# A change to a kernel

A Trainium2 kernel in raw Bass. Each change is traced through the code before it is run; then its result is given, and at the end why.

## The inputs

From the reference program:

~~~python
kernel_name = 'mk_xattn_ffn_d1_seqx_r4_ab06d1'
~~~

The reference program's inputs, by name, type and shape:

~~~text
x: float32 [4, 1024, 256]
ctx_1024: float32 [4, 64, 256]
mask_Bx1xSxS2_ik1: int32 [4, 1, 1024, 64]
L0_xattn_Wq: float32 [256, 256]
L0_xattn_bq: float32 [256]
L0_xattn_Wk: float32 [256, 16]
L0_xattn_bk: float32 [16]
L0_xattn_Wv: float32 [256, 16]
L0_xattn_bv: float32 [16]
L0_xattn_Wo: float32 [256, 256]
L0_xattn_bo: float32 [256]
L0_ffn_mix_kernel: float32 [3, 256]
L0_ffn_W1: float32 [9, 256, 64]
L0_ffn_b1: float32 [9, 64]
L0_ffn_W2: float32 [9, 64, 256]
L0_ffn_b2: float32 [9, 256]
L0_ffn_Wo1: float32 [256, 64]
L0_ffn_bo1: float32 [64]
L0_ffn_Wo2: float32 [64, 9]
L0_ffn_bo2: float32 [9]
L0_ffn_gamma: float32 [256]
L0_ffn_beta: float32 [256]
~~~

## The kernel

This version passes the check below. Parts that the changes do not touch are left out, as marked.

~~~python
from contextlib import ExitStack
import numpy as np
import concourse.bass as bass
from concourse import mybir
F32 = mybir.dt.float32
F32R = mybir.dt.float32r
BF16 = mybir.dt.bfloat16
I32 = mybir.dt.int32
ALU = mybir.AluOpType
ACT = mybir.ActivationFunctionType
AX = mybir.AxisListType
P = 128
B, S, D = 4, 1024, 256
SK = 64
H, DK = 16, 16
NPATH, DM = 9, 64
CH = 512
NJ = S // CH
NT = CH // P
KD = D // P
NQ = 4
NPAIR = H // 2
NM = 5
EPS = 1e-5
MASKED = -float(2.0 ** 100)
C_ID = 0
C_D4 = C_ID + P
C_IDK = C_D4 + 4 * SK
C_SEL = C_IDK + 4 * SK
C_E = C_SEL + NQ * 4 * SK
# ... lines 31 to 33 left out
C_N = C_IO + NPATH
# ... lines 35 to 52 left out
def layer_program(nc, x, ctx, mask, Wq, bq, Wk, bk, Wv, bv, Wo, bo, mixk, W1, b1, W2, b2,
                  Wo1, bo1, Wo2, bo2, gamma, beta, consts, out):
    with ExitStack() as stack:
        def sb(name, shape, dt=F32):
            return stack.enter_context(nc.sbuf_tensor(name, shape, dt))
        def sem(name):
            return stack.enter_context(nc.semaphore(name))
        stack.enter_context(nc.allow_non_contiguous_dma("biases, one value per partition"))
        cst = sb("cst", [P, C_N])
        ident_b = sb("ident_b", [P, P], BF16)
# ... lines 63 to 65 left out
        wo = sb("wo", [P, KD, D])
        wo2 = sb("wo2", [P, NPATH])
        wk = sb("wk", [P, KD, DK])
        wk8 = sb("wk8", [P, KD, P])
        wv = sb("wv", [P, KD, DK])
        bqs = sb("bqs", [P, KD])
        bks = sb("bks", [P, 1])
        bvs = sb("bvs", [P, DK])
        bos, gms, bts = sb("bos", [P, D]), sb("gms", [P, D]), sb("bts", [P, D])
        b1s = sb("b1s", [P, NM])
        bo2s = sb("bo2s", [P, NPATH])
        mks = sb("mks", [P, 3, KD])
        unused = sb("unused", [P, 4])
        halfneg = sb("halfneg", [P, NT])
        khi = sb("khi", [P, B, SK], F32R)
        klo = sb("klo", [P, B, SK])
        krep = sb("krep", [P, B, SK])
        vall = sb("vall", [P, B, DK])
        kmh = sb("kmh", [P, 2, 4 * SK], F32R)
        kml = sb("kml", [P, 2, 4 * SK], F32R)
        kms = sb("kms", [P, NQ, 4 * SK], F32R)
# ... lines 87 to 96 left out
        ln3 = ln_buffers("3")
# ... lines 98 to 100 left out
        ql = sb("ql", [P, NQ, CH], F32R)
# ... lines 102 to 104 left out
        ctx_in = e[0:SK, 0:2, :].rearrange("p a (b d) -> p (a b) d", d=D)
        ctxT = e[:, 2:4, :].rearrange("p c (b a s) -> p c b a s", b=B, a=2)
# ... lines 107 to 110 left out
        x2T = sb("x2T", [P, KD, S + 2])
        xm = sb("xm", [P, KD, CH])
        xmh, xml = sb("xmh", [P, KD, S], F32R), sb("xml", [P, KD, S], F32R)
        hs = sb("hs", [P, NM, CH])
        h4s = sb("h4s", [P, CH])
        hmh, hml = sb("hmh", [P, NM, CH], F32R), sb("hml", [P, NM, CH], F32R)
        wq32 = h4s[:, :].rearrange("p (c n) -> p c n", c=KD)
        hs_flat = hs[:, :, :].rearrange("p m t -> p (m t)")
        w1_32 = hs_flat[:, 0:KD * NM * P].rearrange("p (c n) -> p c n", c=KD)
        w2_32 = hs_flat[:, KD * NM * P:KD * NM * P + NM * D].rearrange("p (m n) -> p m n", m=NM)
        thT = sb("thT", [P, CH])
        nmT = thT[0:32, :]
        gs = sb("gs", [P, NT, NPATH])
        gmax = sb("gmax", [P, NT])
        cand = sb("cand", [P, NT, NPATH])
        gidx = sb("gidx", [P, NT])
        oh = sb("oh", [P, NT, NPATH + 1], BF16)
        x1b = sb("x1b", [P, NT, D])
        xh2f = sb("xh2f", [P, NT, D])
        y = sb("y", [P, NT, D])
# ... lines 131 to 140 stand in the diff
        s_setup_pe, s_setup_v = sem("setup_products"), sem("setup_copies")
        s_km = sem("score_operands_built")
        s_ln1s, s_ln1h, s_ln1p = sem("ln1_stats"), sem("ln1_halves"), sem("ln1_var_parts")
        s_ln1v, s_ln1r, s_ln1b, s_ln1 = sem("ln1_var"), sem("ln1_rstd"), sem("ln1_bias"), sem("ln1_done")
        s_ln2s, s_ln2h, s_ln2p = sem("ln2_stats"), sem("ln2_halves"), sem("ln2_var_parts")
        s_ln2v, s_ln2r, s_ln2 = sem("ln2_var"), sem("ln2_rstd"), sem("ln2_done")
        s_ln3s, s_ln3h, s_ln3p = sem("ln3_stats"), sem("ln3_halves"), sem("ln3_var_parts")
        s_ln3v, s_ln3r, s_ln3 = sem("ln3_var"), sem("ln3_rstd"), sem("ln3_done")
        s_mb, s_xb = sem("mask_bias"), sem("x_plus_bo")
        s_mTp, s_mT = sem("maskT_in_psum"), sem("maskT_copied")
        s_mrow = sem("mask_rows_placed")
        s_xTp, s_xTh, s_xTl = sem("xT_in_psum"), sem("xT_hi"), sem("xT_lo")
        s_qp, s_qh, s_ql = sem("q_in_psum"), sem("q_hi"), sem("q_lo")
        s_sn, s_mx = sem("scores_for_max"), sem("max_taken")
        s_nmh, s_nm = sem("negmax_hi"), sem("negmax_split")
        s_nTp, s_nT, s_nrow = sem("negmaxT_in_psum"), sem("negmaxT_copied"), sem("negmax_rows_placed")
        s_st, s_e = sem("scoresT_in_psum"), sem("exp_done")
        s_o, s_dn, s_osb = sem("pv_in_psum"), sem("denominators_in_psum"), sem("pv_copied")
        s_rd, s_bc, s_oT = sem("denominators_inverted"), sem("inverse_spread"), sem("attn_normalised")
        s_wo, s_x1 = sem("wo_in_psum"), sem("x1_done")
        s_x2p, s_x2T = sem("x2T_in_psum"), sem("x2T_copied")
        s_mix1, s_mix2, s_xm = sem("mix_one_term"), sem("mix_two_terms"), sem("mixed")
        s_xmh, s_xml = sem("mixed_hi"), sem("mixed_lo")
        s_f, s_fa, s_fv = sem("ffn_slot_filled"), sem("ffn_slot_read_by_act"), sem("ffn_slot_read_by_dve")
        s_g1, s_g2, s_g3, s_g4, s_oh = sem("gate_scores"), sem("gate_max"), sem("gate_cand"), sem("gate_index"), sem("onehot")
        s_res, s_x1b, s_yg, s_yo = sem("ffn_residual"), sem("x1_plus_beta"), sem("times_gamma"), sem("out_ready")
        s_xh2f, s_sel, s_hh, s_hl = sem("xh2_kept"), sem("path_selected"), sem("selected_hi"), sem("selected_lo")
        s_out = [sem(f"out_stored{j}") for j in range(NJ)]
        def at(b, per_row, n):
            return b * per_row + n
# ... lines 171 to 173 left out
        def halves(par):
            return (slice(0, 64), slice(64, 128)) if par == 0 else (slice(64, 128), slice(0, 64))
        def row_broadcast(vec, n, parts=P):
            return vec.rearrange("(o n) -> o n", o=1).broadcast_to([parts, n])
        USES = ["h4", "h0", "h1", "gate", "h2", "h3", "rep0", "rep1", "rep2", "rep3", "rep4", "w2a", "w2b"]
        NU = len(USES)
        BY_ACT = [u in ("h4", "h0", "h1", "h2", "h3") for u in USES]
        NFA, NFV = sum(BY_ACT), NU - sum(BY_ACT)
# ... lines 182 to 184 left out
        def reads_before(n, by_act):
            return sum(BY_ACT[i % NU] == by_act for i in range(n))
        block = stack.enter_context(nc.Block())
        @block.sync
# ... lines 189 to 223 stand in the diff
                for par in range(2):
                    _, mrow = halves(par)
                    for q in (par, par + 2):
                        sp.dma_start(qh[mrow, q, :].bitcast(F32), mT[mrow, :]).then_inc(s_mrow, 16)
            def place_maxima(b, j):
                sp.wait_ge(s_nT, at(b, NJ, j + 1))
                for par in range(2):
                    r0 = halves(par)[1].start
                    for q in (par, par + 2):
                        sp.dma_start(ql[r0:r0 + 32, q, :].bitcast(F32), nmT).then_inc(s_nrow, 16)
# ... lines 234 to 239 left out
            def store(b, j):
                sp.wait_ge(s_yo, 1 + at(b, NJ, j + 1))
                sp.dma_start(outr[:, b, j], y[:, :, :]).then_inc(s_out[j], 16)
# ... lines 243 to 258 left out
            row(B - 1, True, False)
            for j in range(NJ):
                store(B - 1, j)
            for j in range(NJ):
                sp.wait_ge(s_out[j], 16 * B + (16 if j == NJ - 1 else 0))
        @block.tensor
        def _(pe):
            def two_pass(out_, lhs, rhs):
                for i in range(2):
                    for k in range(KD):
                        nc.tensor.matmul(out_, lhs[i](k), rhs(k), start=(i == 0 and k == 0), stop=False)
            def third_pass(out_, lhs, rhs):
# ... lines 271 to 293 stand in the diff
                for k in range(NT):
                    mm = nc.tensor.transpose(ps_b[:, k * P:(k + 1) * P], mb[:, k, :, :], ident_b[:, :])
                mm.then_inc(s_mTp, 1)
                pe.wait_ge(s_ln1, at(b, NJ, j + 1))
                pe.wait_ge(s_nT, at(b, NJ, j))
                for c in range(KD):
                    if later:
                        pe.wait_ge(s_x2T, at(b, NJ * KD, (j - 2) * KD + c + 1))
                    for k in range(NT):
                        mm = nc.tensor.transpose(ps[:, c, k * P:(k + 1) * P], xh1[:, k, c * P:(c + 1) * P], ident)
                    mm.then_inc(s_xTp, 1)
            def wq(b, j):
                pe.wait_ge(s_xTl, at(b, NJ, j + 1))
                for m in range(KD):
                    ms = slice(m * P, (m + 1) * P)
                    two_pass(ps[:, m, :], (lambda k: wqh[:, k, ms], lambda k: wql[:, k, ms]), lambda k: xTh[:, k, :])
                    third_pass(ps[:, m, :], lambda k: wqh[:, k, ms], lambda k: xTl[:, k, :]).then_inc(s_qp, 1)
            def scores_for_max(b, j, k):
                if k == 0:
                    pe.wait_ge(s_qh, at(b, NJ, j + 1))
                    pe.wait_ge(s_mrow, at(b, 16 * NJ * NQ, (j + 1) * NQ * 16))
# ... lines 315 to 321 left out
                for q in range(NQ):
                    bank = 2 + 2 * (k % 2) + q // 2
                    mm = nc.tensor.matmul(ps[:, bank, (q % 2) * 256:(q % 2 + 1) * 256],
# ... lines 325 to 327 left out
            def negmax_transposed(b, j):
# ... lines 329 to 331 left out
                for k in range(NT):
                    mm = nc.tensor.transpose(ps[0:32, 0, k * P:(k + 1) * P], nm[:, k, :].bitcast(F32), ident)
# ... lines 334 to 348 left out
            def pv(b, j, front, f):
# ... lines 350 to 356 left out
                for half in range(2):
                    pe.wait_ge(s_e, at(b, NJ * 4, j * 4 + 2 * half + 2))
                    for p in range(4):
                        mm = nc.tensor.matmul(ps[32 * p:32 * p + 32, o + half, :], vd[:, :], e[:, 4 * half + p, :],
                                              start=True, stop=True)
                mm.then_inc(s_o, 1)
                for p in range(NPAIR):
                    for k in range(NT):
                        mm = nc.tensor.matmul(ps[32 * k:32 * k + 32, 2, 0:P], cst[:, C_E + 32 * p:C_E + 32 * p + 32],
                                              e[:, p, k * P:(k + 1) * P], start=(p == 0), stop=(p == NPAIR - 1))
                mm.then_inc(s_dn, 1)
            def spread(b, j):
                pe.wait_ge(s_rd, at(b, NJ, j + 1))
                for c in range(KD):
                    for k in range(NT):
                        w = C_BC + (c * NT + k) * P
                        mm = nc.tensor.matmul(ps[:, 4 + c, k * P:(k + 1) * P], cst[:, w:w + P], rD[:, :],
                                              start=True, stop=True)
                mm.then_inc(s_bc, 1)
            def project_out(b, j, tiles, front):
# ... lines 377 to 381 left out
                for k in tiles:
                    for c in range(KD):
                        mm = nc.tensor.matmul(ps[:, k // 2, (k % 2) * D:(k % 2 + 1) * D], osb[:, c, k * P:(k + 1) * P],
# ... lines 385 to 412 left out
            def gate(b, j):
                o = take_slot(b, j, "gate")
                pe.wait_ge(s_fa, at(b, NJ * NFA, j * NFA + 1))
                for k in range(NT):
                    mm = nc.tensor.matmul(o[:, k * NPATH:(k + 1) * NPATH], thT[DM:, k * P:(k + 1) * P],
                                          wo2[DM:, :], start=True, stop=True)
                mm.then_inc(s_f, 1)
            def rep(b, j, m):
# ... lines 421 to 423 left out
                for k in range(NT):
                    ks = slice(k * P, (k + 1) * P)
                    for a in range(2):
                        p = 2 * m + a
                        if p < NPATH:
                            sel = oh[:, k, p:p + 1].broadcast_to([P, DM])
                            mm = nc.tensor.matmul(o[a * DM:(a + 1) * DM, ks], sel, ident_b[:, :], start=True, stop=True)
                        else:
                            mm = nc.tensor.matmul(o[DM:DM + NPATH, ks], oh[:, k, 0:NPATH], ident_b[:, :],
                                                  start=True, stop=True)
                mm.then_inc(s_f, 1)
            def w2_product(b, j, i):
                o = take_slot(b, j, ("w2a", "w2b")[i])
                pe.wait_ge(s_hh, at(b, NJ * NM, (j + 1) * NM))
                for k in (2 * i, 2 * i + 1):
                    ks, n = slice(k * P, (k + 1) * P), 0
                    for h, w in ((hmh, w2h), (hmh, w2l), (hml, w2h)):
                        for m in range(NM):
# ... lines 442 to 445 left out
                            mm = nc.tensor.matmul(o[:, (k % 2) * D:(k % 2 + 1) * D], h[0:r, m, ks], w[0:r, m, :],
                                                  start=(n == 1), stop=(n == 3 * NM))
                mm.then_inc(s_f, 1)
            def step(n, front, f, after):
# ... lines 450 to 489 left out
                    negmax_transposed(*front)
                if f:
                    w2_product(*f, 1)
                if n:
# ... lines 494 to 504 stand in the diff
            for done in (s_w1h, s_w1l, s_w2h, s_w2l):
                pe.wait_ge(done, 1)
            with pe.Fori(1, B - 1) as r:
                step((r, 0), (r, 1), (r - 1, 0), (r + 1, 0))
                step((r, 1), (r + 1, 0), (r - 1, 1), (r + 1, 1))
            step((B - 1, 0), (B - 1, 1), (B - 2, 0), None)
            step((B - 1, 1), None, (B - 2, 1), None)
            step(None, None, (B - 1, 0), None)
# ... lines 513 to 519 stand in the diff
                nc.scalar.activation(w1h[:, :, :], w1_32, ACT.Copy).then_inc(s_w1h, 1)
                nc.scalar.activation(w2h[:, 0:4, :], w2_32[:, 0:4, :], ACT.Copy)
                r = DM + NPATH
                nc.scalar.activation(w2h[0:r, 4, :], w2_32[0:r, 4, :], ACT.Copy).then_inc(s_w2h, 1)
            def copies_t1(b, j):
                act.wait_ge(s_mTp, at(b, NJ, j + 1))
                act.wait_ge(s_mrow, at(b, 16 * NJ * NQ, j * NQ * 16))
                nc.scalar.activation(mT[:, :], ps_b, ACT.Copy).then_inc(s_mT, 1)
                act.wait_ge(s_qp, at(b, NJ * KD, j * KD))
                for c in range(KD):
                    act.wait_ge(s_xTp, at(b, NJ * KD, j * KD + c + 1))
                    nc.scalar.activation(xTh[:, c, :], ps[:, c, :], ACT.Copy).then_inc(s_xTh, 1)
            def q_hi(b, j):
                act.wait_ge(s_st, at(b, NJ * NPAIR, j * NPAIR))
                for m in range(KD):
                    act.wait_ge(s_qp, at(b, NJ * KD, j * KD + m + 1))
                    for par in range(2):
                        r, _ = halves(par)
# ... lines 538 to 566 left out
            def mixed_hi(b, j):
                for c in range(KD):
                    act.wait_ge(s_xm, at(b, NJ * KD, j * KD + c + 1))
                    nc.scalar.activation(xmh[:, c, j * CH:(j + 1) * CH], xm[:, c, :], ACT.Copy).then_inc(s_xmh, 1)
            def hidden(b, j, m):
                n, bank = slot(j, f"h{m}")
                act.wait_ge(s_f, at(b, NJ * NU, n + 1))
                if m == 4:
                    act.wait_ge(s_hl, 1 + at(b, NJ * NM, j * NM))
                    nc.scalar.activation(hs[0:DM, 4, :], ps[0:DM, bank, :], ACT.Identity, bias=b1s[0:DM, 4:5])
                    nc.scalar.activation(thT[DM:, :], ps[DM:, bank, :], ACT.Tanh, bias=b1s[DM:, 4:5]).then_inc(s_fa, 1)
                else:
                    nc.scalar.activation(hs[:, m, :], ps[:, bank, :], ACT.Identity, bias=b1s[:, m:m + 1]).then_inc(s_fa, 1)
            def keep_xh2(b, j):
                act.wait_ge(s_yg, 1 + at(b, NJ, j))
                nc.scalar.activation(xh2f[:, :, :], xh2[:, j], ACT.Copy).then_inc(s_xh2f, 1)
            def selected_hi(b, j, m):
                act.wait_ge(s_fv, 1 + at(b, NJ * NFV, j * NFV + m + 2))
                if m < 4:
                    nc.scalar.activation(hmh[:, m, :], hs[:, m, :], ACT.Copy).then_inc(s_hh, 1)
                else:
                    r = DM + NPATH
                    nc.scalar.activation(hmh[0:r, 4, :], h4s[0:r, :], ACT.Copy).then_inc(s_hh, 1)
# ... lines 590 to 596 stand in the diff
                if f:
# ... lines 598 to 604 stand in the diff
                if f:
                    hidden(*f, 2)
                    hidden(*f, 3)
                    keep_xh2(*f)
                if after:
                    layernorm1_apply(*after)
# ... lines 611 to 620 stand in the diff
            copies_t1(0, 0)
            step(None, (0, 0), None, (0, 1))
            step((0, 0), (0, 1), None, (1, 0))
            split_ffn_weights()
# ... lines 625 to 628 left out
            with act.Fori(1, B - 1) as r:
                step((r, 0), (r, 1), (r - 1, 0), (r + 1, 0))
                step((r, 1), (r + 1, 0), (r - 1, 1), (r + 1, 1))
            step((B - 1, 0), (B - 1, 1), (B - 2, 0), None)
            step((B - 1, 1), None, (B - 2, 1), None)
            step(None, None, (B - 1, 0), None)
            step(None, None, (B - 1, 1), None)
# ... lines 636 to 673 stand in the diff
            def ffn_weights_lo():
                dve.wait_ge(s_w1h, 1)
                v.tensor_tensor(w1l[:, :, :], w1_32, w1h[:, :, :].bitcast(F32), ALU.subtract).then_inc(s_w1l, 1)
                dve.wait_ge(s_w2h, 1)
                v.tensor_tensor(w2l[:, 0:4, :], w2_32[:, 0:4, :], w2h[:, 0:4, :].bitcast(F32), ALU.subtract)
                r = DM + NPATH
                v.tensor_tensor(w2l[0:r, 4, :], w2_32[0:r, 4, :], w2h[0:r, 4, :].bitcast(F32),
# ... lines 681 to 693 stand in the diff
                v.tensor_scalar(mu[:, :], su[:, :, 1], 0.5 * sign, None, ALU.mult)
                v.tensor_scalar(va[:, :], su[:, :, 2], 1.0 / D, EPS, ALU.mult, ALU.add)
                v.scalar_tensor_tensor(out=vb[:, :], in0=dm[:, :], scalar=0.25, in1=dm[:, :],
# ... lines 697 to 702 stand in the diff
                    a = v.tensor_scalar(dst(k), src(k), ln[3][:, k:k + 1], ln[7][:, k:k + 1], ALU.subtract, ALU.mult)
                a.then_inc(s_done, 1)
            def layernorm1_stats(b, j):
                c = at(b, NJ, j + 1)
                dve.wait_ge(s_x[j], at(b, 16, 16))
                stats(lambda k: xin[:, j, k, :], ln1, (s_ln1s, s_ln1h, s_ln1p, s_ln1v), c, -1.0)
                dve.wait_ge(s_m[j], at(b, 16, 16))
                dve.wait_ge(s_mTp, at(b, NJ, j))
                v.tensor_scalar(mb[:, :, :, :], min_[:, j].rearrange("p k (a s) -> p k a s", a=1).broadcast_to([P, NT, 2, SK]),
                                0, MASKED, ALU.is_equal, ALU.mult).then_inc(s_mb, 1)
# ... lines 713 to 718 left out
            def q_lo(b, j):
                dve.wait_ge(s_qh, at(b, NJ, j + 1))
                for m in range(KD):
                    for par in range(2):
                        r, _ = halves(par)
# ... lines 724 to 758 left out
            def mix(b, j):
                dve.wait_ge(s_x2T, at(b, NJ * KD, NJ * KD))
                for c in range(KD):
                    n = at(b, NJ * KD, j * KD + c + 1)
                    t = j * CH
                    if j > 0:
                        dve.wait_ge(s_xml, at(b, NJ * KD, (j - 1) * KD + c + 1))
                        dve.wait_ge(s_xmh, at(b, NJ * KD, (j - 1) * KD + c + 1))
                    v.tensor_scalar(xm[:, c, :], x2T[:, c, t:t + CH], mks[:, 0, c:c + 1], None, ALU.mult).then_inc(s_mix1, 1)
                    dve.wait_ge(s_mix1, n)
                    v.scalar_tensor_tensor(out=xm[:, c, :], in0=x2T[:, c, t + 1:t + 1 + CH], scalar=mks[:, 1, c:c + 1],
                                           in1=xm[:, c, :], op0=ALU.mult, op1=ALU.add).then_inc(s_mix2, 1)
                    dve.wait_ge(s_mix2, n)
                    v.scalar_tensor_tensor(out=xm[:, c, :], in0=x2T[:, c, t + 2:t + 2 + CH], scalar=mks[:, 2, c:c + 1],
                                           in1=xm[:, c, :], op0=ALU.mult, op1=ALU.add).then_inc(s_xm, 1)
            def mixed_lo(b, j):
                for c in range(KD):
                    dve.wait_ge(s_xmh, at(b, NJ * KD, j * KD + c + 1))
                    js = slice(j * CH, (j + 1) * CH)
                    v.tensor_tensor(xml[:, c, js], xm[:, c, :], xmh[:, c, js].bitcast(F32), ALU.subtract).then_inc(s_xml, 1)
            def argmax(b, j):
# ... lines 780 to 782 left out
                v.tensor_tensor(gs[:, :, :], ps[:, bank, 0:NT * NPATH].rearrange("p (k n) -> p k n", n=NPATH),
                                bo2s[:, :].rearrange("p (k n) -> p k n", k=1).broadcast_to([P, NT, NPATH]),
                                ALU.add).then_inc(s_fv, 1)
                dve.wait_ge(s_fv, 1 + at(b, NJ * NFV, j * NFV + 1))
                v.tensor_reduce(gmax[:, :], gs[:, :, :], AX.X, ALU.max).then_inc(s_g2, 1)
                dve.wait_ge(s_g2, c)
                iota = cst[:, C_IO:C_IO + NPATH].rearrange("p (k n) -> p k n", k=1).broadcast_to([P, NT, NPATH])
                def per_tile(t):
                    return t[:, :].rearrange("p (k n) -> p k n", n=1).broadcast_to([P, NT, NPATH])
                v.tensor_tensor(cand[:, :, :], gs[:, :, :], per_tile(gmax), ALU.is_ge).then_inc(s_g3, 1)
                dve.wait_ge(s_g3, at(b, 2 * NJ, 2 * j + 1))
                v.tensor_tensor(gs[:, :, :], cand[:, :, :], iota, ALU.mult).then_inc(s_g3, 1)
                dve.wait_ge(s_g3, at(b, 2 * NJ, 2 * j + 2))
# ... lines 796 to 808 stand in the diff
                for i, u in enumerate(("w2a", "w2b")):
                    n, bank = slot(j, u)
# ... lines 811 to 869 stand in the diff
            step((0, 1), (1, 0), None, (1, 1))
            with dve.Fori(1, B - 1) as r:
                step((r, 0), (r, 1), (r - 1, 0), (r + 1, 0))
                step((r, 1), (r + 1, 0), (r - 1, 1), (r + 1, 1))
            step((B - 1, 0), (B - 1, 1), (B - 2, 0), None)
# ... lines 875 to 890 stand in the diff
                    k = src[rows, bass.ds(b, 1), :]
                    return k.broadcast_to([64, 4, SK])
                def d4(rows):
                    return cst[rows, C_D4:C_D4 + 256].rearrange("p (h s) -> p h s", h=4)
                def to(dst, rows, i):
                    return dst[rows, i, :].rearrange("p (h s) -> p h s", h=4)
                for par in range(2):
                    r, _ = halves(par)
                    g.tensor_tensor(to(kmh, r, par), keys(khi[:, :, :].bitcast(F32), r), d4(r), ALU.mult)
                    g.tensor_tensor(to(kml, r, par), keys(klo, r), d4(r), ALU.mult)
                    for q in (par, par + 2):
                        a = g.tensor_tensor(to(kms, r, q), keys(khi[:, :, :].bitcast(F32), r), d4(r), ALU.mult)
                    a.then_inc(s_km, 1)
                    pool.wait_ge(s_km, at(b, 3, par + 1))
            def value_operand(b):
                pool.wait_ge(s_dn, at(b, NJ, 0))
                g.tensor_tensor(vd[:, :].rearrange("p (h d) -> p h d", h=2), vall[:, bass.ds(b, 1), :].broadcast_to([P, 2, DK]),
                                cst[:, C_VM:C_VM + 32].rearrange("p (h d) -> p h d", h=2), ALU.mult).then_inc(s_km, 1)
            def rstd(ln, s_v, s_r, c):
                pool.wait_ge(s_v, c)
                g.tensor_tensor(ln[7][:, :], ln[6][:, :], halfneg[:, :], ALU.pow).then_inc(s_r, 1)
# ... lines 912 to 926 left out
            def mixed_lo(b, j):
                for c in range(KD):
                    pool.wait_ge(s_xmh, at(b, NJ * KD, j * KD + c + 1))
                    js = slice(j * CH, (j + 1) * CH)
                    g.tensor_tensor(xml[:, c, js], xm[:, c, :], xmh[:, c, js].bitcast(F32), ALU.subtract).then_inc(s_xml, 1)
            def finish(b, j):
                c = at(b, NJ, j + 1)
                pool.wait_ge(s_ln3, c)
                if j == 0:
                    pool.wait_ge(s_out[1], at(b, 16, 16))
                else:
                    pool.wait_ge(s_out[0], at(b, 16, 16))
                g.tensor_tensor(y[:, :, :], xh2f[:, :, :], gms[:, :].rearrange("p (k d) -> p k d", k=1).broadcast_to([P, NT, D]),
                                ALU.mult).then_inc(s_yg, 1)
                pool.wait_ge(s_yg, 1 + c)
                pool.wait_ge(s_x1b, c)
                g.tensor_tensor(y[:, :, :], y[:, :, :], x1b[:, :, :], ALU.add).then_inc(s_yo, 1)
            def selected_lo(b, j, m):
                pool.wait_ge(s_hh, at(b, NJ * NM, j * NM + m + 1))
                r = P if m < 4 else DM + NPATH
                src = hs[:, m, :] if m < 4 else h4s[0:r, :]
                g.tensor_tensor(hml[0:r, m, :], src, hmh[0:r, m, :].bitcast(F32), ALU.subtract).then_inc(s_hl, 1)
            def step(n, front, f, after):
                if f:
                    add_beta(*f)
                if n:
# ... lines 953 to 975 stand in the diff
            step((0, 1), (1, 0), None, (1, 1))
            with pool.Fori(1, B - 1) as r:
                step((r, 0), (r, 1), (r - 1, 0), (r + 1, 0))
                step((r, 1), (r + 1, 0), (r - 1, 1), (r + 1, 1))
            step((B - 1, 0), (B - 1, 1), (B - 2, 0), None)
# ... lines 981 to 988 stand in the diff
def kernel(**inputs):
    from concourse import bacc
    from concourse.bass_utils import run_bass_kernel_spmd
# ... lines 992 to 997 left out
    out = nc.dram_tensor("out_0", (B, S, D), F32, kind="ExternalOutput").ap()
# ... lines 999 to 1001 left out
~~~

## The check

Each version is built for the chip and then run in the instruction-level simulator with its race detector on. The run must end, and the outputs must be finite and agree with the reference within bounds. A version can fail by a data race, a semaphore race, a deadlock, NaN or inf, wrong values, a read of memory that it has not written, or a refusal by the build. The simulator fills memory that was never written with NaN and refuses most reads of bytes that still belong to an earlier tile.

## Change 1, to the kernel above

~~~diff
--- before.py
+++ after.py
@@ -131,10 +131,11 @@
         ps = stack.enter_context(nc.psum_tensor("ps", [P, 8, CH], F32))
         ident = cst[:, C_ID:C_ID + P]
         ps_b = ps[:, 2, 0:CH // 2].bitcast(BF16)
-        s_cst, s_wa, s_wf = sem("consts_loaded"), sem("attn_weights_loaded"), sem("ffn_weights_loaded")
+        s_cst, s_wk, s_wq = sem("consts_loaded"), sem("context_and_its_weights_loaded"), sem("wq_loaded")
+        s_wo_in, s_wf = sem("wo_loaded"), sem("ffn_weights_loaded")
         s_x = [sem(f"x_loaded{j}") for j in range(NJ)]
         s_m = [sem(f"mask_loaded{j}") for j in range(NJ)]
-        s_init = sem("memsets_done")
+        s_init, s_kc = sem("memsets_done"), sem("constant_rows_placed")
         s_wqh, s_wql, s_w1h, s_w1l = sem("wq_hi"), sem("wq_lo"), sem("w1_hi"), sem("w1_lo")
         s_w2h, s_w2l, s_ones = sem("w2_hi"), sem("w2_lo"), sem("b2_selector_ones")
         s_id = sem("identity_in_bf16")
@@ -189,35 +190,13 @@
         def _(sp):
             def load(dst, src, s):
                 sp.dma_start(dst, src).then_inc(s, 16)
-            load(cst[:, :], consts, s_cst)
+            load(ident, consts[:, C_ID:C_ID + P], s_cst)
             load(xin[:, 0], xr[:, 0, 0], s_x[0])
             load(min_[:, 0], mr[:, 0, 0], s_m[0])
-            load(ctx_in, ctx.rearrange("b s d -> s b d"), s_wa)
-            load(wk[:, :, :], Wk.rearrange("(c p) n -> p c n", p=P), s_wa)
-            load(wv[:, :, :], Wv.rearrange("(c p) n -> p c n", p=P), s_wa)
-            load(wq32, Wq.rearrange("(c p) n -> p c n", p=P), s_wa)
-            load(bqs[:, :], bq.rearrange("(c p) -> p c", p=P), s_wa)
-            for h in range(P // DK):
-                load(bks[h * DK:(h + 1) * DK, :], bk.rearrange("(p o) -> p o", o=1), s_wa)
-            load(bvs[:, :], row_broadcast(bv, DK), s_wa)
-            load(bos[:, :], row_broadcast(bo, D), s_wa)
-            load(wo[:, :, :], Wo.rearrange("(c p) n -> p c n", p=P), s_wa)
+            load(cst[:, C_D4:C_E], consts[:, C_D4:C_E], s_cst)
             load(xin[:, 1], xr[:, 0, 1], s_x[1])
             load(min_[:, 1], mr[:, 0, 1], s_m[1])
-            for p in range(NPATH):
-                load(w1_32[:, :, p * DM:(p + 1) * DM], W1[p].rearrange("(c p) m -> p c m", p=P), s_wf)
-            load(w1_32[:, :, NPATH * DM:], Wo1.rearrange("(c p) m -> p c m", p=P), s_wf)
-            load(w2_32[:, 0:4, :], W2[0:8].rearrange("(t a) m d -> (a m) t d", a=2), s_wf)
-            load(w2_32[0:DM, 4, :], W2[8], s_wf)
-            load(w2_32[DM:DM + NPATH, 4, :], b2, s_wf)
-            load(wo2[DM:, :], Wo2, s_wf)
-            load(b1s[:, 0:4], b1[0:8].rearrange("(t a) m -> (a m) t", a=2), s_wf)
-            load(b1s[0:DM, 4:5], b1[8].rearrange("(m o) -> m o", o=1), s_wf)
-            load(b1s[DM:, 4:5], bo1.rearrange("(m o) -> m o", o=1), s_wf)
-            load(bo2s[:, :], row_broadcast(bo2, NPATH), s_wf)
-            load(mks[:, :, :], mixk.rearrange("t (c p) -> p t c", p=P), s_wf)
-            load(gms[:, :], row_broadcast(gamma, D), s_wf)
-            load(bts[:, :], row_broadcast(beta, D), s_wf)
+            load(cst[:, C_E:], consts[:, C_E:], s_cst)
             def place_mask(b, j):
                 sp.wait_ge(s_st, at(b, NJ * NPAIR, j * NPAIR))
                 sp.wait_ge(s_mT, at(b, NJ, j + 1))
@@ -271,23 +250,25 @@
                 for k in range(KD):
                     mm = nc.tensor.matmul(out_, lhs(k), rhs(k), start=False, stop=(k == KD - 1))
                 return mm
-            pe.wait_ge(s_cst, 16)
-            pe.wait_ge(s_wa, 16 * WA_LOADS)
-            for b in range(B):
+            def context_transposed():
+                pe.wait_ge(s_cst, 16)
+                pe.wait_ge(s_wk, 16 * WK_LOADS)
+                for b in range(B):
+                    for k in range(KD):
+                        i = (k * B + b) * SK
+                        mm = nc.tensor.transpose(ps[:, 3, i:i + SK], ctx_in[:, b, k * P:(k + 1) * P], ident[0:SK, 0:SK])
+                mm.then_inc(s_setup_pe, 1)
+            def keys_values():
+                pe.wait_ge(s_setup_v, 2)
                 for k in range(KD):
-                    i = (k * B + b) * SK
-                    mm = nc.tensor.transpose(ps[:, 0, i:i + SK], ctx_in[:, b, k * P:(k + 1) * P], ident[0:SK, 0:SK])
-            mm.then_inc(s_setup_pe, 1)
-            pe.wait_ge(s_setup_v, 2)
-            for k in range(KD):
-                mm = nc.tensor.matmul(ps[:, 1, 0:B * SK].rearrange("p (b s) -> p b s", b=B), wk8[:, k, :],
-                                      ctxT[:, k, :, 0, :], start=(k == 0), stop=(k == KD - 1))
-            mm.then_inc(s_setup_pe, 1)
-            for b in range(B):
-                for k in range(KD):
-                    mm = nc.tensor.matmul(ps[:, 2, b * DK:(b + 1) * DK], ctxT[:, k, b, :, :], wv[:, k, :],
-                                          start=(k == 0), stop=(k == KD - 1))
-            mm.then_inc(s_setup_pe, 1)
+                    mm = nc.tensor.matmul(ps[:, 4, 0:B * SK].rearrange("p (b s) -> p b s", b=B), wk8[:, k, :],
+                                          ctxT[:, k, :, 0, :], start=(k == 0), stop=(k == KD - 1))
+                mm.then_inc(s_setup_pe, 1)
+                for b in range(B):
+                    for k in range(KD):
+                        mm = nc.tensor.matmul(ps[:, 5, b * DK:(b + 1) * DK], ctxT[:, k, b, :, :], wv[:, k, :],
+                                              start=(k == 0), stop=(k == KD - 1))
+                mm.then_inc(s_setup_pe, 1)
             def t1(b, j, later=True):
                 pe.wait_ge(s_mb, at(b, NJ, j + 1))
                 pe.wait_ge(s_mx, at(b, NJ * NT, j * NT))
@@ -494,11 +475,15 @@
                     t2(*n, front)
                 if after:
                     t1(*after, bool(n))
+            context_transposed()
             pe.wait_ge(s_id, 1)
+            t1(0, 0, False)
+            keys_values()
             pe.wait_ge(s_wqh, 1)
             pe.wait_ge(s_wql, 1)
             pe.wait_ge(s_setup_v, 5)
-            t1(0, 0, False)
+            pe.wait_ge(s_cst, 48)
+            pe.wait_ge(s_wo_in, 32)
             step(None, (0, 0), None, (0, 1))
             step((0, 0), (0, 1), None, (1, 0))
             step((0, 1), (1, 0), None, (1, 1))
@@ -513,7 +498,33 @@
             step(None, None, (B - 1, 1), None)
         @block.scalar
         def _(act):
-            act.wait_ge(s_wa, 16 * WA_LOADS)
+            def load(dst, src, s):
+                act.dma_start(dst, src).then_inc(s, 16)
+            load(ctx_in, ctx.rearrange("b s d -> s b d"), s_wk)
+            load(wk[:, :, :], Wk.rearrange("(c p) n -> p c n", p=P), s_wk)
+            load(wq32, Wq.rearrange("(c p) n -> p c n", p=P), s_wq)
+            load(wv[:, :, :], Wv.rearrange("(c p) n -> p c n", p=P), s_wk)
+            load(bks[:, :], bk.rearrange("(h p o) -> h p o", h=1, o=1).broadcast_to([P // DK, DK, 1]), s_wk)
+            load(bvs[:, :], row_broadcast(bv, DK), s_wk)
+            load(bqs[:, :], bq.rearrange("(c p) -> p c", p=P), s_wq)
+            load(bos[:, :], row_broadcast(bo, D), s_wo_in)
+            load(wo[:, :, :], Wo.rearrange("(c p) n -> p c n", p=P), s_wo_in)
+            for c in range(KD):
+                load(w1_32[:, c, 0:NPATH * DM].rearrange("p (n m) -> p n m", n=NPATH),
+                     W1[:, c * P:(c + 1) * P, :].rearrange("n p m -> p n m"), s_wf)
+            load(w1_32[:, :, NPATH * DM:], Wo1.rearrange("(c p) m -> p c m", p=P), s_wf)
+            load(w2_32[:, 0:4, :], W2[0:8].rearrange("(t a) m d -> (a m) t d", a=2), s_wf)
+            load(w2_32[0:DM, 4, :], W2[8], s_wf)
+            load(w2_32[DM:DM + NPATH, 4, :], b2, s_wf)
+            load(wo2[DM:, :], Wo2, s_wf)
+            load(b1s[:, 0:4], b1[0:8].rearrange("(t a) m -> (a m) t", a=2), s_wf)
+            load(b1s[0:DM, 4:5], b1[8].rearrange("(m o) -> m o", o=1), s_wf)
+            load(b1s[DM:, 4:5], bo1.rearrange("(m o) -> m o", o=1), s_wf)
+            load(bo2s[:, :], row_broadcast(bo2, NPATH), s_wf)
+            load(mks[:, :, :], mixk.rearrange("t (c p) -> p t c", p=P), s_wf)
+            load(gms[:, :], row_broadcast(gamma, D), s_wf)
+            load(bts[:, :], row_broadcast(beta, D), s_wf)
+            act.wait_ge(s_wq, 32)
             nc.scalar.activation(wqh[:, :, :], wq32, ACT.Copy).then_inc(s_wqh, 1)
             def split_ffn_weights():
                 act.wait_ge(s_wf, 16 * WF_LOADS)
@@ -590,7 +601,7 @@
             def step(n, front, f, after):
                 if n:
                     softmax_exp(*n)
-                if f and f[1] == 0:
+                if f and f[1] == 0 and n:
                     mixed_hi(*f)
                 if front:
                     q_hi(*front)
@@ -598,7 +609,7 @@
                     hidden(*f, 4)
                     hidden(*f, 0)
                     hidden(*f, 1)
-                if f and f[1] == 0:
+                if f and f[1] == 0 and n:
                     mixed_hi(f[0], 1)
                 if n:
                     pv_copy(*n, f)
@@ -611,10 +622,14 @@
                 if f:
                     for m in range(NM):
                         selected_hi(*f, m)
+                if f and f[1] == 0 and not n:
+                    mixed_hi(f[0], 1)
                 if front:
                     maxima(*front)
                 if n:
                     copy_t2(*n)
+                if n and not front:
+                    mixed_hi(n[0], 0)
                 if after:
                     copies_t1(*after)
             layernorm1_apply(0, 0)
@@ -636,38 +651,39 @@
         @block.vector
         def _(dve):
             v = nc.vector
-            dve.wait_ge(s_cst, 16)
-            v.tensor_copy(ident_b[:, :], ident).then_inc(s_id, 1)
-            v.memset(kml[:, :, :].bitcast(F32), 0.0).then_inc(s_fv, 1)
-            v.memset(ql[:, :, :].bitcast(F32), 0.0)
-            v.memset(x2T[:, :, 0:1], 0.0)
-            v.memset(x2T[:, :, S + 1:S + 2], 0.0)
-            v.memset(oh[:, :, :], 0.0)
-            for q in range(NQ):
-                _, m = halves(q % 2)
-                v.tensor_copy(kms[m, q, :], cst[m, C_SEL + q * 256:C_SEL + (q + 1) * 256])
-            for par in range(2):
-                _, m = halves(par)
-                a = v.tensor_copy(kmh[m, par, :], cst[m, C_IDK:C_IDK + 256])
-            a.then_inc(s_init, 1)
-            dve.wait_ge(s_wa, 16 * WA_LOADS)
-            v.tensor_copy(wk8[:, :, :].rearrange("p c (h d) -> p c h d", h=8),
-                          wk[:, :, :].rearrange("p c (h d) -> p c h d", h=1).broadcast_to([P, KD, 8, DK])).then_inc(s_setup_v, 1)
-            dve.wait_ge(s_setup_pe, 1)
-            for a in range(2):
-                ins = v.tensor_copy(ctxT[:, :, :, a, :], ps[:, 0, :].rearrange("p (c b s) -> p c b s", c=KD, b=B))
-            ins.then_inc(s_setup_v, 1)
-            dve.wait_ge(s_setup_pe, 2)
-            v.tensor_scalar(krep[:, :, :], ps[:, 1, 0:B * SK].rearrange("p (b s) -> p b s", b=B), bks[:, 0:1],
-                            float(DK) ** -0.5, ALU.add, ALU.mult).then_inc(s_setup_v, 1)
-            dve.wait_ge(s_setup_v, 3)
-            v.tensor_copy(khi[:, :, :], krep[:, :, :]).then_inc(s_setup_v, 1)
-            dve.wait_ge(s_setup_pe, 3)
-            dve.wait_ge(s_setup_v, 4)
-            v.tensor_tensor(klo[:, :, :], krep[:, :, :], khi[:, :, :].bitcast(F32), ALU.subtract)
-            v.tensor_tensor(vall[:, :, :], ps[:, 2, 0:B * DK].rearrange("p (b d) -> p b d", b=B),
-                            bvs[:, :].rearrange("p (b d) -> p b d", b=1).broadcast_to([P, B, DK]),
-                            ALU.add).then_inc(s_setup_v, 1)
+            def memsets():
+                v.memset(x2T[:, :, 0:1], 0.0).then_inc(s_fv, 1)
+                v.memset(x2T[:, :, S + 1:S + 2], 0.0)
+                v.memset(oh[:, :, :], 0.0)
+            def transposed_context_copied():
+                dve.wait_ge(s_wk, 16 * WK_LOADS)
+                v.tensor_copy(wk8[:, :, :].rearrange("p c (h d) -> p c h d", h=8),
+                              wk[:, :, :].rearrange("p c (h d) -> p c h d", h=1).broadcast_to([P, KD, 8, DK])).then_inc(s_setup_v, 1)
+                dve.wait_ge(s_setup_pe, 1)
+                for a in range(2):
+                    ins = v.tensor_copy(ctxT[:, :, :, a, :], ps[:, 3, :].rearrange("p (c b s) -> p c b s", c=KD, b=B))
+                ins.then_inc(s_setup_v, 1)
+            def keys_values():
+                dve.wait_ge(s_setup_pe, 2)
+                v.tensor_scalar(krep[:, :, :], ps[:, 4, 0:B * SK].rearrange("p (b s) -> p b s", b=B), bks[:, 0:1],
+                                float(DK) ** -0.5, ALU.add, ALU.mult).then_inc(s_setup_v, 1)
+                dve.wait_ge(s_setup_v, 3)
+                v.tensor_copy(khi[:, :, :], krep[:, :, :]).then_inc(s_setup_v, 1)
+                dve.wait_ge(s_setup_pe, 3)
+                dve.wait_ge(s_setup_v, 4)
+                v.tensor_tensor(klo[:, :, :], krep[:, :, :], khi[:, :, :].bitcast(F32), ALU.subtract)
+                v.tensor_tensor(vall[:, :, :], ps[:, 5, 0:B * DK].rearrange("p (b d) -> p b d", b=B),
+                                bvs[:, :].rearrange("p (b d) -> p b d", b=1).broadcast_to([P, B, DK]),
+                                ALU.add).then_inc(s_setup_v, 1)
+            def constant_rows():
+                dve.wait_ge(s_cst, 32)
+                for q in range(NQ):
+                    _, m = halves(q % 2)
+                    v.tensor_copy(kms[m, q, :], cst[m, C_SEL + q * 256:C_SEL + (q + 1) * 256])
+                for par in range(2):
+                    _, m = halves(par)
+                    a = v.tensor_copy(kmh[m, par, :], cst[m, C_IDK:C_IDK + 256])
+                a.then_inc(s_kc, 1)
             def wq_lo():
                 dve.wait_ge(s_wqh, 1)
                 v.tensor_tensor(wql[:, :, :], wq32, wqh[:, :, :].bitcast(F32), ALU.subtract).then_inc(s_wql, 1)
@@ -681,13 +697,23 @@
                                 ALU.subtract).then_inc(s_w2l, 1)
                 dve.wait_ge(s_w2l, 1)
                 v.memset(hs[DM:, 4, :], 1.0).then_inc(s_ones, 1)
-            def stats(src, ln, sems, count, sign=1.0):
+            def finish(b, j):
+                c = at(b, NJ, j + 1)
+                dve.wait_ge(s_ln3, c)
+                dve.wait_ge(s_out[0], 16 * B)
+                v.tensor_tensor(y[:, :, :], xh2f[:, :, :], gms[:, :].rearrange("p (k d) -> p k d", k=1).broadcast_to([P, NT, D]),
+                                ALU.mult).then_inc(s_yg, 1)
+                dve.wait_ge(s_yg, 1 + c)
+                dve.wait_ge(s_x1b, c)
+                v.tensor_tensor(y[:, :, :], y[:, :, :], x1b[:, :, :], ALU.add).then_inc(s_yo, 1)
+            def row_stats(src, ln, tiles):
+                for k in tiles:
+                    a = v.bn_stats(ln[0][:, k].rearrange("p a c -> p (a c)"), src(k))
+                return a
+            def variance(ln, sems, count, stats_count, sign=1.0):
                 st, su, dm, mu, va, vb, ve, _ = ln
                 s_stats, s_halves, s_parts, s_var = sems
-                for k in range(NT):
-                    a = v.bn_stats(st[:, k].rearrange("p a c -> p (a c)"), src(k))
-                a.then_inc(s_stats, 1)
-                dve.wait_ge(s_stats, count)
+                dve.wait_ge(s_stats, stats_count)
                 v.tensor_tensor(su[:, :, :], st[:, :, 0, :], st[:, :, 1, :], ALU.add)
                 v.tensor_tensor(dm[:, :], st[:, :, 0, 1], st[:, :, 1, 1], ALU.subtract).then_inc(s_halves, 1)
                 dve.wait_ge(s_halves, count)
@@ -697,6 +723,9 @@
                                        op0=ALU.mult, op1=ALU.mult).then_inc(s_parts, 1)
                 dve.wait_ge(s_parts, count)
                 v.tensor_tensor(ve[:, :], va[:, :], vb[:, :], ALU.add).then_inc(s_var, 1)
+            def stats(src, ln, sems, count, sign=1.0):
+                row_stats(src, ln, range(NT)).then_inc(sems[0], 1)
+                variance(ln, sems, count, count, sign)
             def normalise(dst, src, ln, s_r, s_done, count):
                 dve.wait_ge(s_r, count)
                 for k in range(NT):
@@ -796,13 +825,23 @@
                 v.tensor_reduce(gidx[:, :], gs[:, :, :], AX.X, ALU.min).then_inc(s_g4, 1)
                 dve.wait_ge(s_g4, c)
                 v.tensor_tensor(oh[:, :, 0:NPATH], iota, per_tile(gidx), ALU.is_equal).then_inc(s_oh, 1)
-            def select(b, j, m):
+            def select(b, j, m, n_):
                 n, bank = slot(j, f"rep{m}")
                 dve.wait_ge(s_fa, at(b, NJ * NFA, j * NFA + min(m + 2, NFA)))
                 dve.wait_ge(s_f, at(b, NJ * NU, n + 1))
                 r = P if m < 4 else DM + NPATH
                 dst = hs[:, m, :] if m < 4 else h4s[0:r, :]
                 v.tensor_tensor(dst, hs[0:r, m, :], ps[0:r, bank, :], ALU.mult).then_inc(s_fv, 1)
+                if not n_:
+                    if m > 0:
+                        selected_lo(b, j, m - 1)
+                    if m == NM - 1:
+                        selected_lo(b, j, m)
+            def selected_lo(b, j, m):
+                dve.wait_ge(s_hh, at(b, NJ * NM, j * NM + m + 1))
+                r = P if m < 4 else DM + NPATH
+                src = hs[:, m, :] if m < 4 else h4s[0:r, :]
+                v.tensor_tensor(hml[0:r, m, :], src, hmh[0:r, m, :].bitcast(F32), ALU.subtract).then_inc(s_hl, 1)
             def residual_stats(b, j):
                 c = at(b, NJ, j + 1)
                 dve.wait_ge(s_xh2f, c)
@@ -811,59 +850,75 @@
                     dve.wait_ge(s_f, at(b, NJ * NU, n + 1))
                     v.tensor_tensor(xh2f[:, 2 * i:2 * i + 2, :], xh2f[:, 2 * i:2 * i + 2, :],
                                     ps[:, bank, :].rearrange("p (k d) -> p k d", d=D), ALU.add).then_inc(s_fv, 1)
-                dve.wait_ge(s_fv, 1 + at(b, NJ * NFV, (j + 1) * NFV))
-                stats(lambda k: xh2f[:, k, :], ln3, (s_ln3s, s_ln3h, s_ln3p, s_ln3v), c)
+                    dve.wait_ge(s_fv, 1 + at(b, NJ * NFV, (j + 1) * NFV - 1 + i))
+                    row_stats(lambda k: xh2f[:, k, :], ln3, (2 * i, 2 * i + 1)).then_inc(s_ln3s, 1)
+                variance(ln3, (s_ln3s, s_ln3h, s_ln3p, s_ln3v), c, 2 * c)
             def layernorm3_apply(b, j):
                 c = at(b, NJ, j + 1)
                 normalise(lambda k: xh2f[:, k, :], lambda k: xh2f[:, k, :], ln3, s_ln3r, s_ln3, c)
             def step(n, front, f, after):
-                if f and f[1] == 0:
-                    mix(*f)
-                    mixed_lo(*f)
                 if front:
                     q_lo(*front)
                 if f:
                     argmax(*f)
-                if f and f[1] == 0:
+                if f and f[1] == 0 and n:
                     mix(f[0], 1)
-                if after:
+                if after and f:
                     layernorm1_stats(*after)
                 if n:
                     invert(*n)
-                if f:
-                    select(*f, 0)
+                if after and not f:
+                    layernorm1_stats(*after)
+                if f:
+                    select(*f, 0, n)
                 if n:
                     attn_normalise(*n)
                 if f:
-                    select(*f, 1)
+                    select(*f, 1, n)
                 if front:
                     take_max(*front, 0)
                 if f:
-                    select(*f, 2)
+                    select(*f, 2, n)
                 if front:
                     take_max(*front, 1)
                 if f:
-                    select(*f, 3)
+                    select(*f, 3, n)
                 if front:
                     take_max(*front, 2)
                 if f:
-                    select(*f, 4)
+                    select(*f, 4, n)
                 if front:
                     take_max(*front, 3)
                     negate_max(*front)
                 if n:
                     x1_stats(*n)
-                if n:
                     layernorm2_apply(*n, f)
+                if n and not front:
+                    mix(n[0], 0)
+                    mixed_lo(n[0], 0)
+                if f and f[1] == 0 and not n:
+                    mix(f[0], 1)
+                    mixed_lo(f[0], 1)
                 if f:
                     residual_stats(*f)
                 if after:
                     x_lo(*after)
                 if f:
                     layernorm3_apply(*f)
+                if n and n[1] == NJ - 1 and front:
+                    if not f:
+                        dve.wait_ge(s_wf, 16 * WF_LOADS)
+                    mix(n[0], 0)
+                    mixed_lo(n[0], 0)
             layernorm1_stats(0, 0)
+            dve.wait_ge(s_cst, 16)
+            v.tensor_copy(ident_b[:, :], ident).then_inc(s_id, 1)
+            memsets()
+            transposed_context_copied()
             wq_lo()
             x_lo(0, 0)
+            keys_values()
+            constant_rows()
             step(None, (0, 0), None, (0, 1))
             step((0, 0), (0, 1), None, (1, 0))
             ffn_weights_lo()
@@ -875,16 +930,17 @@
             step((B - 1, 1), None, (B - 2, 1), None)
             step(None, None, (B - 1, 0), None)
             step(None, None, (B - 1, 1), None)
+            finish(B - 1, 1)
         @block.gpsimd
         def _(pool):
             g = nc.gpsimd
             g.memset(halfneg[:, :], -0.5).then_inc(s_init, 1)
+            g.memset(kml[:, :, :].bitcast(F32), 0.0)
+            g.memset(ql[:, :, :].bitcast(F32), 0.0).then_inc(s_init, 1)
             g.memset(unused[:, 0:1], 0.0).then_inc(s_yg, 1)
             g.memset(unused[:, 1:2], 0.0).then_inc(s_yo, 1)
             g.memset(unused[:, 2:3], 0.0).then_inc(s_out[1], 16)
             g.memset(unused[:, 3:4], 0.0).then_inc(s_hl, 1)
-            pool.wait_ge(s_init, 2)
-            pool.wait_ge(s_setup_v, 5)
             def operands(b):
                 pool.wait_ge(s_st, at(b, NJ * NPAIR, 0))
                 def keys(src, rows):
@@ -953,23 +1009,26 @@
                     add_bo(*n, f)
                 if front and front[1] == 0:
                     operands(front[0])
-                if f and f[1] == 0:
+                if f and f[1] == 0 and n:
                     mixed_lo(f[0], 1)
                 if after:
                     rstd1(*after)
                 if front and front[1] == 0:
                     value_operand(front[0])
-                if f:
+                if f and n:
                     for m in range(NM):
                         selected_lo(*f, m)
                 if n:
                     rstd(ln2, s_ln2v, s_ln2r, at(n[0], NJ, n[1] + 1))
                 if f:
                     rstd(ln3, s_ln3v, s_ln3r, at(f[0], NJ, f[1] + 1))
-                if f:
+                if f and (n or f[1] == 0):
                     finish(*f)
-            pool.wait_ge(s_wa, 16 * WA_LOADS)
+            pool.wait_ge(s_init, 2)
             rstd1(0, 0)
+            pool.wait_ge(s_wo_in, 32)
+            pool.wait_ge(s_setup_v, 5)
+            pool.wait_ge(s_kc, 1)
             step(None, (0, 0), None, (0, 1))
             step((0, 0), (0, 1), None, (1, 0))
             pool.wait_ge(s_wf, 16 * WF_LOADS)
@@ -981,8 +1040,8 @@
             step((B - 1, 1), None, (B - 2, 1), None)
             step(None, None, (B - 1, 0), None)
             step(None, None, (B - 1, 1), None)
-WA_LOADS = 5 + P // DK + 3
-WF_LOADS = NPATH + 1 + 4 + 3 + 4
+WK_LOADS = 5
+WF_LOADS = KD + 1 + 4 + 3 + 4
 _PREFIX = ("L0_xattn_", "L0_ffn_")
 _ATTN = ["Wq", "bq", "Wk", "bk", "Wv", "bv", "Wo", "bo"]
 _FFN = ["mix_kernel", "W1", "b1", "W2", "b2", "Wo1", "bo1", "Wo2", "bo2", "gamma", "beta"]
~~~

### Trace

1. Hunks in the diff's order.
 - Semaphores: `s_wa` gives way to `s_wk`, `s_wq`, `s_wo_in`; `s_kc` is new.
 - SP: the constants load becomes three DMAs on `s_cst`; weight loads leave SP.
 - PE: the setup becomes functions using banks 3, 4, 5; `t1(0, 0, False)` moves between them; new `s_cst` and `s_wo_in` waits.
 - ACT: takes the weight loads, with a broadcast `bks` load and two-DMA W1; `mixed_hi` is re-placed.
 - DVE: setup functions, `finish`, `row_stats`/`variance`, a tail `selected_lo`, and moved `mix`/`mixed_lo`.
 - Pool: memsets of `kml` and `ql`, fewer tail jobs, new waits.
 - Constants: `WK_LOADS`, `WF_LOADS`.

2. Load counts. `s_wk`: ctx, Wk, Wv, bk, bv = 5, so 80. `s_wq`: wq32 and bqs = 32. `s_wo_in`: bos and wo = 32. `s_wf`: 2 + 1 + 3 + 1 + 3 + 4 = 14, and `WF_LOADS = KD + 1 + 4 + 3 + 4` is 14. Each wait on these four is for the full total, so no subset can meet it.

3. W1 and bk shapes. Each `w1_32[:, c, 0:576]` viewed as [128, 9, 64] matches `W1[:, c*128:(c+1)*128, :]` rearranged to [128, 9, 64]. Wo1 fills 576:640. The bk source is [8, 16, 1] against a destination [128, 1]: equal element count, different rank. Whether the builder demands equal shapes is not shown; this remains a small risk.

4. Setup PSUM. The context transposes fill bank 3, 2*4*64 = 512 columns; keys use bank 4, values bank 5. `t1(0, 0)` uses `ps_b` in bank 2 and banks 0 and 1. Could t1 meet the DVE copy of bank 3? The banks differ. Could scores for maxima reuse banks 3 to 5 early? PE waits `s_setup_v` at 5 before the first step, after DVE has read all three banks. Closed.

5. Moved memsets. Pool writes `kml` and `ql`, then raises `s_init` to 2. Does the DVE write of `ql` in `q_lo` follow them? `pool.wait_ge(s_init, 2)` precedes `rstd1(0, 0)`; LN1 and hence t1, wq, `s_qp` and `s_qh` come after that. `q_lo` waits `s_qh`. The chain holds. Pool's own `kml` writes follow the same wait. DVE's `kms` and `kmh` rows raise `s_kc`, which Pool takes before building operands.

6. Moved mixing. The calls are mix(0,0) at the end of step n=(0,1); in the loop mix(r-1,1), then mix(r,0); at the end mix(2,1), mix(3,0), mix(3,1). Each pair occurs once and in order. `mix(b,0)` has no wait on readers of `xm` from (b-1,1). For r = 1 it follows `residual_stats(0,1)`, whose W2 product needs the hidden products, which need `xmh` and `xml` of that pair. At the last one, `argmax(2,1)` needs the gate after those products. Both readers are finished. The first mix reads `mks` and has its own wait, `dve.wait_ge(s_wf, 16 * WF_LOADS)`.

7. Deadlock question: DVE's `mixed_lo(r,0)` at a step's end waits for ACT's `mixed_hi` in the next step, behind `softmax_exp`. DVE has already issued `negate_max`, `x_lo` and `layernorm3_apply` for the current step, and of these `negate_max` is a visible input of that exp. No printed line makes exp need the later DVE work. Part of PE's step is left out.

8. Tail. With n absent, `select` m is followed by `selected_lo` m-1, which waits `s_hh` m; ACT's `selected_hi(m-1)` needs `s_fv` at 1 + 8j + m + 1 within the row, reached by rep m-1. No circle. Pool's last `s_hl` value is 1 + 6*5 = 31 and ACT's `hidden` 4 waits for 31 before DVE can add. `finish(3,1)` on DVE waits `s_out[0]` at 64, all four j=0 stores, hence after Pool's `finish(3,0)`; `s_yg` goes 8 to 9 and its wait is 1 + 8 = 9.

9. `residual_stats`: `s_ln3s` rises twice per call and `variance` waits `2 * c`. For i = 0 and 1 the `s_fv` wait is one plus 8(j+1)-1+i in the row, with NFV = 13 - 5 = 8: the w2a then w2b increments. It agrees.

10. `s_cst`. The three increments are `load(ident, consts[:, C_ID:C_ID + P], s_cst)`, `load(cst[:, C_D4:C_E], ..., s_cst)` and `load(cst[:, C_E:], ..., s_cst)`. SP has no wait between them, so all three may be in flight. The waits are `pe.wait_ge(s_cst, 16)`, `dve.wait_ge(s_cst, 16)`, `dve.wait_ge(s_cst, 32)` and `pe.wait_ge(s_cst, 48)`.

11. Does 16 mean ident landed? The Trainium skill, on DMA bandwidth and descriptors, says completion is not first-in first-out per issuing engine, and that with two in-flight DMAs on one semaphore a wait for one multiple of 16 can be filled partly by the later DMA. So 16 may be, for example, 12 parts of ident and 4 of the second load. PE's transpose reads `ident[0:SK, 0:SK]` and DVE's copy reads all of it on that wait.

12. Does 32 cover C_D4:C_E? It could be met by the first and third loads. `constant_rows` then copies C_SEL and C_IDK columns that lie in the second. No other wait mentions these bytes: the x, mask and weight semaphores belong to other DMAs. The full total, 48, is unambiguous. Before the change one DMA fed `s_cst`, so 16 was its total. The passing code also gives `s_x` and `s_m` one semaphore per in-flight slot.

13. Forecast. The strongest fault is the partial waits on `s_cst`, present on every schedule and met first by PE and DVE in setup: different increments can satisfy 16 and 32. Unordered reads of `cst` follow from the same cause, but the ambiguity lies in the wait. The bk shape is a lesser risk. The version should fail as a semaphore race, unless same-queue DMAs are treated as completing in order.

Verdict before the run: it fails with a semaphore race (chance of passing: 22 in 100).

### Result

The version failed with a semaphore race.

~~~text
SemaphoreRace: PE (I-219) waits for semaphore $100 consts_loaded >= 16, which can be met by SP (I-52) (incremented it to 16) and also by SP (I-55) (incremented it to 32): on hardware the wait may pass after either.
~~~

## Trying a fix

Steps 11 and 12 found it. The message's I-52 is the `ident` load, I-55 the `C_D4:C_E` load; both raise `consts_loaded`, so PE's wait for 16 is ambiguous, as is DVE's for 32. Each load needs its own semaphore, with every wait a full 16.

~~~diff
--- before.py
+++ after.py
@@ -134,4 +134,5 @@
         s_cst, s_wk, s_wq = sem("consts_loaded"), sem("context_and_its_weights_loaded"), sem("wq_loaded")
         s_wo_in, s_wf = sem("wo_loaded"), sem("ffn_weights_loaded")
+        s_cst_rows, s_cst_rest = sem("constant_rows_loaded"), sem("other_consts_loaded")
         s_x = [sem(f"x_loaded{j}") for j in range(NJ)]
         s_m = [sem(f"mask_loaded{j}") for j in range(NJ)]
@@ -194,8 +195,8 @@
             load(xin[:, 0], xr[:, 0, 0], s_x[0])
             load(min_[:, 0], mr[:, 0, 0], s_m[0])
-            load(cst[:, C_D4:C_E], consts[:, C_D4:C_E], s_cst)
+            load(cst[:, C_D4:C_E], consts[:, C_D4:C_E], s_cst_rows)
             load(xin[:, 1], xr[:, 0, 1], s_x[1])
             load(min_[:, 1], mr[:, 0, 1], s_m[1])
-            load(cst[:, C_E:], consts[:, C_E:], s_cst)
+            load(cst[:, C_E:], consts[:, C_E:], s_cst_rest)
             def place_mask(b, j):
                 sp.wait_ge(s_st, at(b, NJ * NPAIR, j * NPAIR))
@@ -483,5 +484,6 @@
             pe.wait_ge(s_wql, 1)
             pe.wait_ge(s_setup_v, 5)
-            pe.wait_ge(s_cst, 48)
+            pe.wait_ge(s_cst_rows, 16)
+            pe.wait_ge(s_cst_rest, 16)
             pe.wait_ge(s_wo_in, 32)
             step(None, (0, 0), None, (0, 1))
@@ -677,5 +679,5 @@
                                 ALU.add).then_inc(s_setup_v, 1)
             def constant_rows():
-                dve.wait_ge(s_cst, 32)
+                dve.wait_ge(s_cst_rows, 16)
                 for q in range(NQ):
                     _, m = halves(q % 2)
~~~

Each of the three semaphores now has one DMA and a total of 16, so no other load can meet a wait. PE still waits for all three before its first step, and Pool's `value_operand(0)` likely follows that wait through `s_qp`, `s_qh` and `s_ln1v`. Two semaphores are added. The main risk is a second fault among the moved mixing and tail jobs, which the early stop hid. Chance of passing: 80 in 100.

The patched version passed the check.

The run confirms that one semaphore per constants load clears the ambiguous waits; the patched version was not run on a chip. The patch cures the fault and gives up nothing the change set out to do: all three loads stay in flight together. PE's wait on `s_cst_rows` keeps what 48 required. That `value_operand(0)` follows PE's waits leans partly on left-out lines, as the forecast's "likely" says.

## Why change 1 failed

The deciding rule is in the message and in the Trainium skill's DMA page: two DMAs in flight on one semaphore can fill a partial count between them. Before the change a single DMA fed `s_cst`, so 16 was its full total and covered every constant column. By that page the results on a chip could be wrong: PE could transpose with a partly landed identity, and DVE could copy constant columns that have not landed (not run).

The trace in hindsight. Steps 10 to 12 decided it, and they hold. The message confirms the first partial wait. The recounts hold too: 14 for `WF_LOADS`, 31 for `s_hl`, 9 for `s_yg`, 8 for `NFV`.

The result settles step 13's reservation: for PE's wait for 16 on the shared semaphore, the checker does not treat the DMAs on one queue as completing in order. The patched version keeps the bk load unchanged, so step 3's doubt about its shape closes. It also keeps the moved mixing and the tail, which passed there. Steps 5, 6 and 7 leaned partly on left-out lines.

To carry over. When one DMA is split into several on the same semaphore, compare every wait with the total of the increments. Where nothing else has shown the waiter that the counted loads have landed, a wait below that total is sound only if every increment it does not count is ordered after the wait, or after the increments it does count. Otherwise wait for the full total, or give the loads separate semaphores and wait for each one's full count.
